# A change to a kernel

A Trainium2 kernel in raw Bass. Each change is traced through the code before it is run; then its result is given, and at the end why.

## The kernel

This version passes the check below. Parts that the changes do not touch are left out, as marked.

~~~python
from contextlib import ExitStack
import concourse.bass as bass
from concourse import mybir
F32 = mybir.dt.float32
F32R = mybir.dt.float32r
BF16 = mybir.dt.bfloat16
I32 = mybir.dt.int32
U32 = mybir.dt.uint32
U8 = mybir.dt.uint8
ALU = mybir.AluOpType
ACT = mybir.ActivationFunctionType
AX = mybir.AxisListType
P = 128
EPS = 1e-5
MASKED = -float(2**104)
TURN = 4
class Stage:
    def __init__(self, eng, name, shift):
        self.eng, self.reg = eng, eng.alloc_register(name)
        eng.reg_mov(self.reg, TURN + shift + 1)
    def number(self, j):
        return j.at + 1 if j.turn is None else self.eng.snap(self.reg)
    def begin(self, j):
        if j.turn is not None:
            self.eng.reg_add(self.reg, self.reg, 1)
class Count:
    def __init__(self, at, turn=None):
        self.at, self.turn = at, turn
    def plus(self, n):
        return Count(self.at + n, self.turn)
    def times(self, factor, more=0):
        if self.turn is None:
            return factor * self.at + more
        return self.turn * (factor * TURN) + (factor * self.at + more)
    def rounds(self, slots):
        if self.turn is None:
            return self.at // slots
        return self.turn * (TURN // slots) + self.at // slots
    def slot(self, slots):
        return self.at % slots
    def at_least(self, n):
        least = self.at if self.turn is None else TURN + self.at
        assert self.turn is None or least >= n
        return least >= n
    def within(self, n):
        return self.turn is not None or 0 <= self.at < n
def loop_end(last):
    return (last - 4) // TURN * TURN
def run(eng, first, last, body, loop_from=TURN):
    loop_to = loop_end(last)
    for n in range(first, loop_from):
        body(Count(n))
    with eng.Fori(loop_from // TURN, loop_to // TURN) as turn:
        for at in range(TURN):
            body(Count(at, turn))
    for n in range(loop_to, last):
        body(Count(n))
def build(nc, x, ctx, mask, g_attn, g_ffn, w_gate, w_exp, b_exp, out):
    B, S, D = x.shape
    M = ctx.shape[1]
    E = w_gate.shape[1]
    N = B * S
    KC = D // P
    MC = 3
    MP = M // MC
    MAIN = MP // 16 * 16
    ME = M + M % 2
    SE, MG = S + E, ME + E
    QUAD = S // 32 * 32
    HALF = D // 2
    KS = KC - 1
    SCALE = 1.0 / float(D) ** 0.5
    REGION = 4096
    TILES = (N + E * (P - 1)) // P
    TAIL = loop_end(B + 2)
    SNAP = TAIL - 2
    EARLY = -(-(SNAP * S - E * (P - 1)) // P) // TURN * TURN
    NO_TOKEN = N
    LIST = E * REGION + P
    FILL = 64
# ... lines 81 to 83 left out
    mid = nc.dram_tensor("mid_rows", (N + 1, D), F32, kind="Internal").ap()
    lst = nc.dram_tensor("token_list", (LIST, 4), F32, kind="Internal").ap()
    with ExitStack() as stack:
        def sb(name, shape, dt=F32):
            return stack.enter_context(nc.sbuf_tensor(name, shape, dt))
        def ps(name):
            return stack.enter_context(nc.psum_tensor(name, [P, 512], F32))
        def sem(name):
            return stack.enter_context(nc.semaphore(name))
        ident = sb("ident", [P, P])
        ones_bf = sb("ones_bf", [P, P], BF16)
        before = sb("before", [P, P], BF16)
# ... lines 96 to 103 left out
        tile_no = sb("tile_no", [1, TILES - EARLY, E])
        tile_row = sb("tile_row", [1, TILES - EARLY])
        zeros = sb("zeros", [1, P])
        w_raw = sb("w_raw", [P, 2, D])
        w_hi = sb("w_hi", [P, E * KC * D], F32R)
        w_lo = sb("w_lo", [P, E * KC * D], F32R)
        late = w_lo[:, (B - 2) * D:B * D]
        unused = late[:, 0:FILL * 4].bitcast(F32).rearrange("p (f c) -> p f c", c=4)
        ones = late[:, FILL * 4:FILL * 4 + P].bitcast(F32)
        mask_u8 = late[0:B, D:D + 128].bitcast(U8)[:, 0:M]
        wg_sb = sb("wg_sb", [P, KC, E])
        wg_mid = sb("wg_mid", [P, KC, E])
        b_part = [sb(f"b_part{i}", [E * KC, P], BF16) for i in range(3)]
        b_rows = sb("b_rows", [P, D], BF16)
        mask_add = sb("mask_add", [P, M], BF16)
        wg_part = sb("wg_part", [P, E])
        any_valid = sb("any_valid", [B, 1])
        any_diag = sb("any_diag", [B, B])
        gate_in = sb("gate_in", [P, 2])
        gate_th = sb("gate_th", [P, 2])
        gv = sb("gv", [P, B])
        x_sb = sb("x_sb", [S, 4, D])
        ctx_sb = sb("ctx_sb", [P, 4, MC, SE + D])
        xn = sb("xn", [S, D])
        xnT_hi = sb("xnT_hi", [P, KS, SE], F32R)
        xnT_lo = sb("xnT_lo", [P, KS, SE], F32R)
        xnT_full = sb("xnT_full", [P, SE])
        ctxT_hi = sb("ctxT_hi", [P, KS, MG], F32R)
        ctxT_lo = sb("ctxT_lo", [P, KS, MG], F32R)
        ctxT_full = sb("ctxT_full", [P, MG])
        pr = sb("pr", [SE, M])
        x2 = sb("x2", [S, 2, D])
        b_raw, b_rest = x2[0:E * KC, 1, 0:P], [x2[0:E * KC, 1, (i + 1) * P:(i + 2) * P] for i in range(2)]
        st1 = sb("st1", [S, 2, 6])
        mv1 = sb("mv1", [S, 2, 2])
        ve1 = sb("ve1", [S, 2, 2])
        ln1 = sb("ln1", [S, 2, 2])
        st2 = sb("st2", [S, 2, 6])
        mv2 = sb("mv2", [S, 2, 2])
# ... lines 143 to 189 left out
        ctx_ps = [ps("ctx_ps0"), ps("ctx_ps1")]
        score_ps = [ps("score_ps0"), ps("score_ps1")]
        read_both = stack.enter_context(nc.psum_tensor("read_both", [P, 1024], F32))
# ... lines 193 to 199 left out
        wg_sum_ps = small_ps[:, 320:320 + E]
        count_ps = prob_ps[0:1, KC * S:KC * S + E]
        row_ps = ctx_ps
        y_ps = score_ps
        gate_ld, wg_ld, b_ld, mask_ld = sem("gate_ld"), sem("wg_ld"), sem("b_ld"), sem("mask_ld")
        w_ld = [sem(f"w_ld{i}") for i in range(2)]
        w_hi_ok, w_lo_ok = sem("w_hi_ok"), sem("w_lo_ok")
        x_ld = [sem(f"x_ld{i}") for i in range(4)]
        ctx_ld = [sem(f"ctx_ld{i}") for i in range(4)]
        fill_st, zero_st, b_mv = sem("fill_st"), sem("zero_st"), sem("b_mv")
        mid_st = [sem(f"mid_st{i}") for i in range(2)]
        list_st = [sem(f"list_st{i}") for i in range(4)]
        list_ld = [sem(f"list_ld{i}") for i in range(4)]
        row_ld = [sem(f"row_ld{i}") for i in range(4)]
        out_st = [sem(f"out_st{i}") for i in range(4)]
        const = sem("const")
        pick_ok, pad_ok = sem("pick_ok"), sem("pad_ok")
        mask_clear, b_clear, ident_ok, select_ok = sem("mask_clear"), sem("b_clear"), sem("ident_ok"), sem("select_ok")
        fill_ok, zero_ok, mask_ok, b_ok = sem("fill_ok"), sem("zero_ok"), sem("mask_ok"), sem("b_ok")
        set_dve, any_ok, valid_mm, th_ok, gv_ok = (sem(n) for n in ("set_dve", "any_ok", "valid_mm", "th_ok", "gv_ok"))
        st1_ok, mv1_ok, ve1_ok, rs1_ok, nm1_ok, xn_ok = (
            sem(n) for n in ("st1_ok", "mv1_ok", "ve1_ok", "rs1_ok", "nm1_ok", "xn_ok"))
        xnT_mm, xnT_ok = sem("xnT_mm"), sem("xnT_ok")
        ctxT_mm = sem("ctxT_mm")
        ctxT_hi_ok, ctxT_ok = sem("ctxT_hi_ok"), sem("ctxT_ok")
        xnT_hi_ok, xnT_full_ok, ctxT_full_ok = sem("xnT_hi_ok"), sem("xnT_full_ok"), sem("ctxT_full_ok")
        score_mm, max_ok, nbias_ok, pr_ok = sem("score_mm"), sem("max_ok"), sem("nbias_ok"), sem("pr_ok")
        prT_mm, prT_ok, read_mm = sem("prT_mm"), sem("prT_ok"), sem("read_mm")
        rinv_ok, rscale_ok, x2_ok = sem("rinv_ok"), sem("rscale_ok"), sem("x2_ok")
        st2_ok, mv2_ok, ve2_ok, rs2_ok, id_ok = (
            sem(n) for n in ("st2_ok", "mv2_ok", "ve2_ok", "rs2_ok", "id_ok"))
        wg_part_ok, wg_mm, wg_ok = sem("wg_part_ok"), sem("wg_mm"), sem("wg_ok")
        std_ok, lgx_ok, lg_ok, gr_ok = sem("std_ok"), sem("lgx_ok"), sem("lg_ok"), sem("gr_ok")
        lmax_ok, lsh_ok, lsum_ok, key_ok, kmax_ok, hot_ok = (
            sem(n) for n in ("lmax_ok", "lsh_ok", "lsum_ok", "key_ok", "kmax_ok", "hot_ok"))
# ... lines 235 to 241 left out
        CONSTS = 14
        block = stack.enter_context(nc.Block())
        def make_map(eng, step, ok, late, part):
            tiles = TILES - EARLY if late else EARLY
            first = EARLY if late else 0
# ... lines 247 to 263 left out
            else:
# ... lines 265 to 270 left out
                eng.tensor_scalar(tile_expert[:, first:first + tiles], t_exp[:, 0:tiles], float(E - 1), None,
                                  ALU.min).then_inc(ok, 1)
                if not late:
                    step(eng.tensor_scalar(cum_cut[:, 1:E + 1], cum[:, :], float(EARLY), None, ALU.min))
                    eng.tensor_tensor(done[:, 0:E], cum_cut[:, 1:E + 1], cum_cut[:, 0:E], ALU.subtract).then_inc(ok, 1)
        @block.sync
        def _(sp):
            def load(j):
                sp.dma_start(x_sb[:, j.slot(4), :], x_rows[bass.ds(j.times(S), S), :]).then_inc(x_ld[j.slot(4)], 16)
                rows_of = ctx[bass.ds(j.times(1), 1), :, :].rearrange("o (p c) d -> p (o c) d", c=MC)
                sp.dma_start(ctx_sb[0:MAIN, j.slot(4), :, SE:], rows_of[0:MAIN, :, :]).then_inc(ctx_ld[j.slot(4)], 16)
                sp.dma_start(ctx_sb[MAIN:MP, j.slot(4), :, SE:], rows_of[MAIN:MP, :, :]).then_inc(ctx_ld[j.slot(4)], 16)
            def load_w(w):
                sp.dma_start(w_raw[:, w.slot(2), :], w_exp[bass.ds(w.times(P), P), :]).then_inc(w_ld[w.slot(2)], 16)
            load(Count(0))
            load(Count(1))
            sp.dma_start(b_raw, b_exp.rearrange("e (c f) -> (e c) f", f=P)).then_inc(b_ld, 16)
            load_w(Count(0))
            load(Count(2))
            load(Count(3))
            load_w(Count(1))
            sp.wait_ge(fill_ok, 2)
            sp.dma_start(lst[0:E * REGION, :].rearrange("(p n r) c -> p n (r c)", p=P, r=FILL),
                         unused[:, :, :].rearrange("p (n r) c -> p n (r c)", n=1).to_broadcast([P, E * REGION // (P * FILL), FILL * 4])
                         ).then_inc(fill_st, 16)
            sp.dma_start(lst[E * REGION:LIST, :], unused[:, 0, :]).then_inc(fill_st, 16)
            sp.wait_ge(zero_ok, 1)
            sp.dma_start(mid[N:N + 1, :].rearrange("o (k p) -> o k p", p=P),
                         zeros[:, :].rearrange("o (k p) -> o k p", k=1).to_broadcast([1, KC, P])).then_inc(zero_st, 16)
            sp.wait_ge(b_clear, 1)
            for i in range(3):
                sp.wait_ge(b_ok, (1, 3, 5)[i])
                sp.dma_start(b_rows[i * E:(i + 1) * E, :].rearrange("e (k p) -> e k p", p=P), b_part[i][:, :]
                             ).then_inc(b_mv, 16)
            def batch(i):
                if i.plus(2).within(B):
                    sp.wait_ge(w_lo_ok, i.times(1, 1))
                    load_w(i.plus(2))
                sp.wait_ge(x2_ok, i.times(1, 1))
                sp.dma_start(mid[bass.ds(i.times(S), S), :], x2[:, i.slot(2), :]).then_inc(mid_st[i.slot(2)], 16)
                if i.plus(4).within(B):
                    load(i.plus(4))
            run(sp, 0, B - 2, batch)
            def load_list(t):
                base = sp.value_load(tile_base[0:1, bass.ds(t.times(1), 1)], min_val=0, max_val=LIST - P)
                if t.at_least(4):
                    sp.wait_ge(take_ok, t.times(1, -3))
                sp.dma_start(li[:, bass.ds(t.times(1), 1), :].rearrange("p o c -> p (o c)"), lst[bass.ds(base, P), :]
                             ).then_inc(list_ld[t.slot(4)], 16)
            for s in range(4):
                sp.wait_ge(list_st[s], 16 * ((SNAP - s + 3) // 4))
            sp.wait_ge(early_map_ok, 2)
            for t in range(4):
                load_list(Count(t))
# ... lines 325 to 328 left out
            for s in range(2):
                sp.wait_ge(mid_st[s], 16 * (B // 2))
            for s in range(4):
                sp.wait_ge(list_st[s], 16 * (B // 4))
            sp.wait_ge(late_map_ok, 2)
            run(sp, EARLY, TILES, load_list, loop_from=EARLY)
            for s in range(4):
                sp.wait_ge(out_st[s], 16 * ((TILES - s + 3) // 4))
        @block.gpsimd
        def _(pool):
# ... lines 339 to 342 left out
                               pattern=[[-1, P]], channel_multiplier=1).then_inc(ident_ok, 1)
            pool.memset(ones[:, :], 1.0).then_inc(const, 1)
            pool.memset(half[:, :], -0.5).then_inc(const, 1)
            pool.memset(eps[:, :], EPS).then_inc(const, 1)
            pool.memset(minus[:, :], -1.0).then_inc(const, 1)
            pool.memset(ones_bf[:, :], 1.0).then_inc(const, 1)
            if ME > M:
                pool.memset(ctxT_hi[:, :, M:ME].bitcast(F32), 0.0).then_inc(pad_ok, 1)
                pool.memset(ctxT_lo[:, :, M:ME].bitcast(F32), 0.0).then_inc(pad_ok, 1)
                pool.memset(ctxT_full[:, M:ME], 0.0).then_inc(pad_ok, 1)
            pool.wait_ge(const, 5)
            filing = Stage(pool, "filing", -2)
            gathering = Stage(pool, "gathering", 4)
            scattering = Stage(pool, "scattering", 0)
            def split(w):
                pool.tensor_tensor(w_lo[:, bass.ds(w.times(D), D)], w_raw[:, w.slot(2), :],
                                   w_hi[:, bass.ds(w.times(D), D)].bitcast(F32), ALU.subtract).then_inc(w_lo_ok, 1)
            def stats1(j):
                a = j.slot(2)
                if j.at_least(2):
                    pool.wait_ge(xn_ok, j.times(1, -1))
                pool.wait_ge(mv1_ok, j.times(1, 1))
# ... lines 365 to 374 left out
            def name(j):
                b = j.slot(4)
                if j.at_least(4):
                    pool.wait_ge(list_st[b], j.rounds(4) * 16)
                pool.tensor_copy(pay[:, b, 0:1], token_ids[0:S, bass.ds(j.times(1), 1)]).then_inc(id_ok, 1)
            def stats2(j):
                a, b = j.slot(2), j.slot(4)
# ... lines 382 to 385 left out
                if w.within(B):
                    pool.wait_ge(w_ld[w.slot(2)], w.rounds(2) * 16 + 16)
                    pool.wait_ge(w_hi_ok, w.times(1, 1))
                pool.wait_ge(ve2_ok, j.times(1, 1))
# ... lines 390 to 392 left out
            def file(j):
                now = filing.number(j)
                pool.wait_ge(pos_ok, now)
                pool.wait_ge(scale_ok, now)
                filing.begin(j)
                pool.indirect_dma_start(lst, bass.IndirectOffsetOnAxis(pos[:, j.slot(4):j.slot(4) + 1], 0),
                                        pay[:, j.slot(4), :], None).then_inc(list_st[j.slot(4)], 16)
# ... lines 400 to 420 left out
            def late_constants():
                pool.memset(b_rows[:, :], 0.0).then_inc(b_clear, 1)
                pool.memset(b_pick[:, :, :], 0.0).then_inc(pick_ok, 1)
                for i in range(3):
                    pool.wait_ge(pick_ok, i + 1)
                    pool.affine_select(out=b_pick[:, :, :], in_=b_pick[:, :, :], compare_op=ALU.not_equal, fill=1.0,
                                       base=-E * i, pattern=[[-1, E], [0, P]], channel_multiplier=1).then_inc(pick_ok, 1)
                pool.memset(unused[:, :, :], 0.0).then_inc(fill_ok, 1)
                pool.wait_ge(fill_ok, 1)
                pool.memset(unused[:, :, 0:1], float(NO_TOKEN)).then_inc(fill_ok, 1)
# ... lines 431 to 452 left out
            def gather(t):
# ... lines 454 to 465 left out
                pool.indirect_dma_start(rows[:, b, :], None, source,
                                        bass.IndirectOffsetOnAxis(take[:, b:b + 1], 0)).then_inc(row_ld[b], 16)
            def scatter(t):
                b = t.slot(4)
                now = scattering.number(t)
                pool.wait_ge(put_ok, now)
                pool.wait_ge(y_ok, now)
                scattering.begin(t)
                pool.indirect_dma_start(out, bass.IndirectOffsetOnAxis(put[:, b:b + 1], 0), res[:, b, :], None,
                                        bounds_check=N - 1, oob_is_err=False).then_inc(out_st[b], 16)
            def tile(i):
                if i.plus(4).within(TILES):
                    gather(i.plus(4))
                if i.within(TILES):
                    scatter(i)
            def batch_and_tiles(i):
                batch(i)
                at = i.at if i.turn is None else 0
                if at == B - 2:
                    tile(Count(-4))
                    tile(Count(-3))
                if at == B:
                    tile(Count(-1))
                    tile(Count(0))
# ... lines 490 to 495 left out
        def _(act):
            act.dma_start(mask_u8[:, :], mask).then_inc(mask_ld, 16)
            act.dma_start(wg_sb[:, :, :], w_gate.rearrange("(k p) e -> p k e", p=P)).then_inc(wg_ld, 16)
            act.dma_start(gate_in[:, 0:1], g_attn.rearrange("(a b) -> a b", a=1).to_broadcast([P, 1])).then_inc(gate_ld, 16)
            act.dma_start(gate_in[:, 1:2], g_ffn.rearrange("(a b) -> a b", a=1).to_broadcast([P, 1])).then_inc(gate_ld, 16)
            def gates():
                act.wait_ge(gate_ld, 32)
                act.activation(gate_th[:, :], gate_in[:, :], ACT.Tanh).then_inc(th_ok, 1)
            def ctx_part(j, k):
                act.wait_ge(ctxT_mm, j.times(4, k + 1))
                if k == 0 and j.at_least(1):
                    act.wait_ge(score_mm, j.times(1))
                if k < KS:
                    act.activation(ctxT_hi[:, k, 0:M], ctx_ps[k % 2][:, 0:M], ACT.Copy).then_inc(ctxT_hi_ok, 1)
                else:
                    act.activation(ctxT_full[:, 0:M], ctx_ps[k % 2][:, 0:M], ACT.Copy).then_inc(ctxT_full_ok, 1)
            def tile(t):
                act.wait_ge(rnT_mm, t.times(1, 1))
                if t.at_least(2):
                    act.wait_ge(y_mm, t.times(1, -1))
                act.activation(rnT_hi[:, t.slot(2), :], row_ps[t.slot(2)][:, :], ACT.Copy).then_inc(rnT_hi_ok, 1)
            def weights(j):
                a = j.slot(2)
                act.wait_ge(nbias_ok, j.times(1, 1))
                if j.at_least(1):
                    act.wait_ge(prT_mm, j.times(1))
                if j.at_least(2):
                    act.wait_ge(rinv_ok, j.times(1, -1))
                act.wait_ge(gr_ok, j.times(1, 1))
                act.activation(pr[0:S, :], score_ps[a][0:S, 0:M], ACT.Exp, bias=nbias[:, a:a + 1], scale=SCALE,
                               accum_out=psum_row[:, a:a + 1]).then_inc(pr_ok, 1)
            def router_rows(j):
                act.wait_ge(max_ok, j.times(1, 1))
                act.wait_ge(lgx_ok, j.times(1, 1))
                if j.at_least(1):
                    act.wait_ge(prT_mm, j.times(1))
                act.activation(pr[QUAD:SE, :], score_ps[j.slot(2)][QUAD:SE, 0:M], ACT.Copy).then_inc(gr_ok, 1)
            def turned_weights(j):
                act.wait_ge(prT_mm, j.times(1, 1))
                if j.at_least(4):
                    act.wait_ge(read_mm, j.times(1, -3))
                act.activation(ctx_sb[0:MP, j.slot(4), :, 0:SE],
                               prob_ps[0:MP, 0:MC * SE].rearrange("p (c s) -> p c s", c=MC), ACT.Copy).then_inc(prT_ok, 1)
            def turned_x(j):
                act.wait_ge(xnT_mm, j.times(1, 1))
                if j.at_least(1):
                    act.wait_ge(score_mm, j.times(1))
                act.activation(xnT_hi[:, :, 0:S], xT_ps[:, 0:KS * S].rearrange("p (k s) -> p k s", k=KS),
                               ACT.Copy).then_inc(xnT_hi_ok, 1)
            def apply1(j):
                a = j.slot(2)
                act.wait_ge(nm1_ok, j.times(1, 1))
                if j.at_least(1):
                    act.wait_ge(xnT_mm, j.times(1))
                act.activation(xn[:, :], x_sb[:, j.slot(4), :], ACT.Identity, bias=ln1[:, a, 1:2],
                               scale=ln1[:, a, 0:1]).then_inc(xn_ok, 1)
            def batch(i):
# ... lines 553 to 574 left out
                if at == B:
                    tile(Count(1))
                if soon.within(B):
                    if at != -2:
                        turned_x(soon)
                    ctx_part(soon, 2)
                if ahead.within(B):
                    act.wait_ge(w_ld[ahead.slot(2)], ahead.rounds(2) * 16 + 16)
                if soon.within(B):
                    ctx_part(soon, 3)
                    if at == -2:
                        turned_x(soon)
                        gates()
                if ahead.within(B):
                    if at == B - 2:
                        turned_weights(ahead)
                    else:
                        router_rows(ahead)
                    act.activation(w_hi[:, bass.ds(ahead.times(D), D)], w_raw[:, ahead.slot(2), :], ACT.Copy
                                   ).then_inc(w_hi_ok, 1)
                    if at != B - 2:
# ... lines 596 to 599 left out
        def _(dve):
# ... lines 601 to 608 left out
            def stats1(j):
                a = j.slot(2)
                dve.wait_ge(x_ld[j.slot(4)], j.rounds(4) * 16 + 16)
                dve.bn_stats(st1[:, a, :], x_sb[:, j.slot(4), :]).then_inc(st1_ok, 1)
            def aggregate1(j):
                a = j.slot(2)
                now = aggregating1.number(j)
                if j.at_least(2):
                    dve.wait_ge(nm1_ok, j.times(1, -1))
                dve.wait_ge(st1_ok, now)
                aggregating1.begin(j)
                dve.bn_aggr(mv1[:, a, :], st1[:, a, :]).then_inc(mv1_ok, 1)
            def sum_router():
                dve.wait_ge(wg_ld, 16)
                dve.tensor_reduce(wg_part[:, :], wg_sb[:, :, :].rearrange("p k e -> p e k"), AX.X, ALU.add).then_inc(wg_part_ok, 1)
            def mark_valid():
                dve.wait_ge(ident_ok, 2)
                dve.tensor_copy(ident_bf[:, :], ident[:, :]).then_inc(select_ok, 1)
                dve.wait_ge(mask_ok, 2)
                dve.tensor_scalar(any_diag[:, :], ident[0:B, 0:B], any_valid[:, :], None, ALU.mult).then_inc(any_ok, 1)
            def which_valid():
                dve.wait_ge(valid_mm, 1)
                dve.wait_ge(th_ok, 1)
                dve.tensor_scalar(gv[:, :], valid_ps, gate_th[:, 0:1], None, ALU.mult).then_inc(gv_ok, 1)
            def center_router():
                dve.wait_ge(wg_mm, 1)
                dve.scalar_tensor_tensor(wg_mid[:, :, :], wg_sum_ps.rearrange("p (o e) -> p o e", o=1).to_broadcast([P, KC, E]),
                                         -1.0 / D, wg_sb[:, :, :], ALU.mult, ALU.add).then_inc(wg_ok, 1)
                dve.wait_ge(wg_ok, 1)
                dve.tensor_copy(xnT_hi[:, :, S:SE], wg_mid[:, 0:KS, :]).then_inc(wg_ok, 1)
                dve.tensor_copy(ctxT_hi[:, :, ME:MG], wg_mid[:, 0:KS, :]).then_inc(wg_ok, 1)
                dve.wait_ge(wg_ok, 3)
                dve.tensor_tensor(xnT_lo[:, :, S:SE], wg_mid[:, 0:KS, :], xnT_hi[:, :, S:SE].bitcast(F32), ALU.subtract
                                  ).then_inc(wg_ok, 1)
                dve.tensor_tensor(ctxT_lo[:, :, ME:MG], wg_mid[:, 0:KS, :], xnT_hi[:, :, S:SE].bitcast(F32), ALU.subtract
                                  ).then_inc(wg_ok, 1)
                dve.tensor_copy(xnT_full[:, S:SE], wg_mid[:, KS, :]).then_inc(wg_ok, 1)
                dve.tensor_copy(ctxT_full[:, ME:MG], wg_mid[:, KS, :]).then_inc(wg_ok, 1)
            def split_biases():
                dve.wait_ge(b_ld, 16)
                dve.tensor_copy(b_part[0][:, :], b_raw).then_inc(b_ok, 1)
                dve.wait_ge(b_ok, 1)
                dve.tensor_tensor(b_rest[0], b_raw, b_part[0][:, :], ALU.subtract).then_inc(b_ok, 1)
                dve.wait_ge(b_ok, 2)
                dve.tensor_copy(b_part[1][:, :], b_rest[0]).then_inc(b_ok, 1)
                dve.wait_ge(b_ok, 3)
                dve.tensor_tensor(b_rest[1], b_rest[0], b_part[1][:, :], ALU.subtract).then_inc(b_ok, 1)
                dve.wait_ge(b_ok, 4)
                dve.tensor_copy(b_part[2][:, :], b_rest[1]).then_inc(b_ok, 1)
                dve.wait_ge(gv_ok, 1)
                dve.wait_ge(const, CONSTS)
                dve.wait_ge(acc_ok, 1)
            def residual(j):
                a = j.slot(2)
                if j.at_least(2):
                    dve.wait_ge(mid_st[a], j.rounds(2) * 16)
                dve.wait_ge(rscale_ok, j.times(1, 1))
                dve.wait_ge(read_mm, j.times(1, 1))
                dve.scalar_tensor_tensor(x2[:, a, :], read_ps, rscale[:, a:a + 1], x_sb[:, j.slot(4), :],
                                         ALU.mult, ALU.add).then_inc(x2_ok, 1)
            def x_logits(j):
                dve.wait_ge(std_ok, j.times(1, 1))
                dve.tensor_scalar(lgx[:, j.slot(2), :], score_ps[j.slot(2)][0:S, ME:MG], std1[:, j.slot(4), :], None, ALU.mult
                                  ).then_inc(lgx_ok, 1)
            def logits(j):
                a = j.slot(2)
                dve.wait_ge(lgx_ok, j.times(1, 1))
                dve.scalar_tensor_tensor(lg[:, a, :], pg_ps, rscale[:, a:a + 1], lgx[:, a, :], ALU.mult, ALU.add
                                         ).then_inc(lg_ok, 1)
            def stats2(j):
                dve.wait_ge(x2_ok, j.times(1, 1))
                dve.bn_stats(st2[:, j.slot(2), :], x2[:, j.slot(2), :]).then_inc(st2_ok, 1)
            def aggregate2(j):
                now = aggregating2.number(j)
                if j.at_least(2):
                    dve.wait_ge(rs2_ok, j.times(1, -1))
                dve.wait_ge(st2_ok, now)
                aggregating2.begin(j)
                dve.bn_aggr(mv2[:, j.slot(2), :], st2[:, j.slot(2), :]).then_inc(mv2_ok, 1)
            def choose(j, part):
# ... lines 689 to 692 left out
                elif part == 1:
                    dve.wait_ge(lmax_ok, j.times(1, 1))
                    if j.at_least(2):
                        dve.wait_ge(lsum_ok, j.times(1, -1))
                    dve.tensor_scalar(lsh[:, a, :], lg[:, a, :], lmax[:, :], None, ALU.subtract).then_inc(lsh_ok, 1)
                elif part == 2:
                    dve.wait_ge(lsh_ok, j.times(1, 1))
# ... lines 700 to 722 left out
            def take_rows(t):
                dve.wait_ge(list_ld[t.slot(4)], t.rounds(4) * 16 + 16)
                if t.at_least(4):
                    dve.wait_ge(row_ld[t.slot(4)], t.rounds(4) * 16)
                dve.tensor_copy(take[:, t.slot(4):t.slot(4) + 1],
                                li[:, bass.ds(t.times(1), 1), 0:1].rearrange("p o c -> p (o c)")).then_inc(take_ok, 1)
            def tile(i):
                t = i.plus(4)
                if t.within(TILES):
                    take_rows(t)
                t = i.plus(1)
                if t.within(TILES):
                    dve.wait_ge(rnT_mm, t.times(1, 1))
                    if t.at_least(2):
                        dve.wait_ge(y_mm, t.times(1, -1))
                    dve.wait_ge(rnT_hi_ok, t.times(1, 1))
                    dve.tensor_tensor(rnT_lo[:, t.slot(2), :], row_ps[t.slot(2)][:, :],
                                      rnT_hi[:, t.slot(2), :].bitcast(F32), ALU.subtract).then_inc(rnT_ok, 1)
                t = i.plus(2)
                if t.within(TILES):
                    dve.wait_ge(row_ld[t.slot(4)], t.rounds(4) * 16 + 16)
                    if t.at_least(2):
                        dve.wait_ge(rnT_mm, t.times(1, -1))
                    dve.tensor_scalar(rn[:, t.slot(2), :], rows[:, t.slot(4), :],
                                      li[:, bass.ds(t.times(1), 1), 3:4].rearrange("p o c -> p (o c)"),
                                      li[:, bass.ds(t.times(1), 1), 2:3].rearrange("p o c -> p (o c)"),
                                      ALU.subtract, ALU.mult).then_inc(rn_ok, 1)
                t = i
                if t.within(TILES):
                    b = t.slot(4)
                    if t.at_least(4):
                        dve.wait_ge(out_st[b], t.rounds(4) * 16)
                    dve.tensor_copy(put[:, b:b + 1], li[:, bass.ds(t.times(1), 1), 0:1].rearrange("p o c -> p (o c)")
                                    ).then_inc(put_ok, 1)
                    dve.wait_ge(y_mm, t.times(1, 1))
                    dve.scalar_tensor_tensor(res[:, b, :], y_ps[t.slot(2)][:, :],
                                             li[:, bass.ds(t.times(1), 1), 1:2].rearrange("p o c -> p (o c)"),
                                             rows[:, b, :], ALU.mult, ALU.add).then_inc(y_ok, 1)
            early_steps, late_steps = [0], [0]
            def early_step(ins):
                early_steps[0] += 1
                ins.then_inc(early_map_step, 1)
                dve.wait_ge(early_map_step, early_steps[0])
            def late_step(ins):
                late_steps[0] += 1
                ins.then_inc(late_map_step, 1)
                dve.wait_ge(late_map_step, late_steps[0])
            def read_counts(late):
                dve.wait_ge(count_mm, late + 1)
                dve.wait_ge(prT_ok, B if late else TAIL + 1)
                dve.tensor_scalar(cnt_i[:, :], count_ps, float(P - 1) if late else 0.0, None, ALU.add
                                  ).then_inc(count_ok, 1)
                dve.wait_ge(count_ok, 2 * late + 1)
                dve.tensor_scalar(til_i[:, :], cnt_i[:, :], 7, None, ALU.arith_shift_right).then_inc(count_ok, 1)
            def batch_and_tiles(i):
# ... lines 778 to 783 left out
                    for part in range(2, 6):
                        make_map(dve, early_step, early_map_ok, 0, part)
                if at == B - 2:
                    tile(Count(-4))
                    tile(Count(-3))
                if at == B:
                    tile(Count(0))
            def low_part(j, k):
                dve.wait_ge(ctxT_hi_ok, j.times(KS, k + 1))
                dve.tensor_tensor(ctxT_lo[:, k, 0:M], ctx_ps[k % 2][:, 0:M], ctxT_hi[:, k, 0:M].bitcast(F32), ALU.subtract
                                  ).then_inc(ctxT_ok, 1)
            def greatest(j):
                a = j.slot(2)
                dve.wait_ge(score_mm, j.times(1, 1))
                dve.tensor_reduce(nmax[:, a:a + 1], score_ps[a][0:S, 0:M], AX.X, ALU.max, negate=True
                                  ).then_inc(max_ok, 1)
            def exp_bias(j):
                a = j.slot(2)
                dve.wait_ge(max_ok, j.times(1, 1))
                if j.at_least(2):
                    dve.wait_ge(pr_ok, j.times(1, -1))
                dve.tensor_scalar(nbias[:, a:a + 1], nmax[:, a:a + 1], SCALE, None, ALU.mult).then_inc(nbias_ok, 1)
# ... lines 806 to 875 left out
            def turned_x(j):
                dve.wait_ge(xnT_hi_ok, j.times(1, 1))
                dve.tensor_tensor(xnT_lo[:, :, 0:S], xT_ps[:, 0:KS * S].rearrange("p (k s) -> p k s", k=KS),
                                  xnT_hi[:, :, 0:S].bitcast(F32), ALU.subtract).then_inc(xnT_ok, 1)
                dve.tensor_copy(xnT_full[:, 0:S], xT_ps[:, KS * S:KC * S]).then_inc(xnT_full_ok, 1)
            run(dve, -3, B + 2, batch_and_tiles)
            for n in range(2, 2 * TURN):
# ... lines 883 to 886 left out
                    dve.wait_ge(early_map_ok, 3)
                if n < 7:
                    make_map(dve, late_step, late_map_ok, 1, n - 1)
            run(dve, 2 * TURN, TILES, tile, loop_from=2 * TURN)
        @block.tensor
        def _(pe):
            def ctx_turn(j, k):
                if k == 0:
                    pe.wait_ge(ctx_ld[j.slot(4)], j.rounds(4) * 32 + 32)
                if k >= 2:
                    pe.wait_ge(ctxT_ok, j.times(KS, k - 1))
                elif k == 1 and j.at_least(1):
                    pe.wait_ge(ctxT_full_ok, j.times(1))
                elif j.at_least(1):
                    pe.wait_ge(ctxT_ok, j.times(KS))
                for c in range(MC):
                    last = pe.transpose(ctx_ps[k % 2][:, c * MP:(c + 1) * MP],
                                        ctx_sb[0:MP, j.slot(4), c, SE + k * P:SE + (k + 1) * P], ident[0:MP, 0:MP])
                    if c == MC - 1:
                        last.then_inc(ctxT_mm, 1)
            def x_turn(j):
                pe.wait_ge(xn_ok, j.times(1, 1))
                for k in range(KC):
                    last = pe.transpose(xT_ps[:, k * S:(k + 1) * S], xn[:, k * P:(k + 1) * P],
                                        ident[0:S, 0:S])
                last.then_inc(xnT_mm, 1)
            def scores(j):
                a = j.slot(2)
                pe.wait_ge(xnT_ok, j.times(1, 1))
                pe.wait_ge(xnT_full_ok, j.times(1, 1))
                pe.wait_ge(ctxT_ok, j.times(KS, KS))
                pe.wait_ge(ctxT_full_ok, j.times(1, 1))
                for k in range(KS):
                    pe.matmul(score_ps[a][0:SE, 0:MG], xnT_hi[:, k, :], ctxT_hi[:, k, :], start=(k == 0), stop=False)
                    pe.matmul(score_ps[a][0:SE, 0:MG], xnT_lo[:, k, :], ctxT_hi[:, k, :], start=False, stop=False)
                    pe.matmul(score_ps[a][0:SE, 0:MG], xnT_hi[:, k, :], ctxT_lo[:, k, :], start=False, stop=False)
                pe.matmul(score_ps[a][0:SE, 0:MG], xnT_full[:, :], ctxT_full[:, :], start=False, stop=False)
                pe.matmul(score_ps[a][0:S, 0:M], ident_bf[:, bass.ds(j.times(1), 1)].to_broadcast([P, S]), mask_add[:, :],
                          start=False, stop=True).then_inc(score_mm, 1)
            def turn_weights(j):
                pe.wait_ge(pr_ok, j.times(1, 1))
                for c in range(MC):
                    last = pe.transpose(prob_ps[0:MP, c * SE:(c + 1) * SE], pr[:, c * MP:(c + 1) * MP],
                                        ident[0:SE, 0:SE])
                last.then_inc(prT_mm, 1)
            def ranks(j):
                a = j.slot(2)
                pe.wait_ge(hot_ok, j.times(1, 1))
                pe.wait_ge(acc_ok, j.times(1, 1))
                pe.matmul(rank_ps, ones_bf[:, 0:S], acc[:, :], start=True, stop=False)
                pe.matmul(rank_ps, before[0:S, 0:S], hot[:, a, :], start=False, stop=True).then_inc(rank_mm, 1)
            def read_out(j, c):
                a = j.slot(2)
                if c == 0:
                    pe.wait_ge(prT_ok, j.times(1, 1))
                    if j.at_least(1):
                        pe.wait_ge(x2_ok, j.times(1))
                        pe.wait_ge(lg_ok, j.times(1))
                turned = ctx_sb[0:MP, j.slot(4), c, :]
                pe.matmul(read_a, turned[:, 0:S], turned[:, S:SE + HALF], start=(c == 0), stop=(c == MC - 1))
                last = pe.matmul(read_b, turned[:, 0:S], turned[:, SE + HALF:], start=(c == 0), stop=(c == MC - 1))
                if c == MC - 1:
                    last.then_inc(read_mm, 1)
            def expert_of(t):
                return pe.value_load(tile_expert[0:1, bass.ds(t.times(1), 1)], min_val=0, max_val=E - 1)
            def tile(i):
                expert = expert_of(i) if i.within(TILES) else None
                turn_rows(i.plus(1))
                products(i, expert)
            def turn_rows(t):
                if t.within(TILES):
                    a = t.slot(2)
                    pe.wait_ge(rn_ok, t.times(1, 1))
                    if t.at_least(2):
                        pe.wait_ge(rnT_ok, t.times(1, -1))
                    for k in range(KC):
                        last = pe.transpose(row_ps[a][:, k * P:(k + 1) * P], rn[:, a, k * P:(k + 1) * P], ident[:, :])
                    last.then_inc(rnT_mm, 1)
            def products(t, expert, then=None):
                if t.within(TILES):
# ... lines 967 to 980 left out
                    pe.matmul(y_ps[a][:, :], b_pick[:, bass.ds(expert, 1), :].rearrange("q o p -> q (o p)"), b_rows[:, :],
                              start=False, stop=True).then_inc(y_mm, 1)
            def count():
                pe.matmul(count_ps, ones_bf[0:S, 0:1], acc[0:S, :], start=True, stop=True).then_inc(count_mm, 1)
            def last_turns():
                ranks(Count(B - 2))
                turn_rows(Count(1))
            def batch(i):
# ... lines 989 to 999 left out
                if at == -1:
                    pe.wait_ge(select_ok, 1)
                    pe.wait_ge(mask_ok, 2)
                    pe.wait_ge(wg_ok, 7)
                    if ME > M:
                        pe.wait_ge(pad_ok, 3)
                if at == -1:
                    ctx_turn(turned, 0)
                    ctx_turn(turned, 1)
                if at == B - 2:
                    pe.wait_ge(xnT_ok, B)
                    pe.wait_ge(xnT_full_ok, B)
                    turn_weights(now)
                if scored.within(B):
# ... lines 1014 to 1030 left out
                if i.plus(-2).within(B) and at != B:
                    ranks(i.plus(-2))
                if now.within(B) and at < B - 2:
                    read_out(now, 0)
                if at == B - 1:
                    tile(Count(-1))
                if at == TAIL:
                    pe.wait_ge(count_ok, 1)
                if turned.within(B):
                    if at != -2:
                        x_turn(turned)
                    ctx_turn(turned, 2)
                    ctx_turn(turned, 3)
                    if at == -2:
                        x_turn(turned)
                        valid_sum()
                if at == B - 2:
                    read_out(now, 2)
                    turn_weights(scored)
                if now.within(B) and at < B - 2:
                    read_out(now, 1)
                if now.within(B) and at < B - 2:
                    read_out(now, 2)
            def router_sum():
                pe.wait_ge(const, 1)
                pe.wait_ge(wg_part_ok, 1)
                pe.matmul(wg_sum_ps, ones[:, :], wg_part[:, :], start=True, stop=True).then_inc(wg_mm, 1)
            def valid_sum():
                pe.wait_ge(any_ok, 1)
                pe.matmul(valid_ps, ones[0:B, :], any_diag[:, :], start=True, stop=True).then_inc(valid_mm, 1)
            pe.wait_ge(ident_ok, 2)
            for n in range(-2, 0):
# ... lines 1063 to 1073 left out
_INS = ["x", "ctx_2048", "mask_BxS2_bk0", "g_xattn", "g_ffn", "L0_ffn_Wg", "L0_ffn_W", "L0_ffn_b"]
def kernel(**inputs):
    import numpy as _np
    import concourse.bacc as _bacc
    from concourse import mybir as _mybir
    from concourse.bass_utils import run_bass_kernel_spmd as _run
    nc = _bacc.Bacc("TRN2", target_bir_lowering=False, num_devices=1)
    arrays, args = {}, []
    for name in _INS:
        a = _np.ascontiguousarray(inputs[name])
        if name == "L0_ffn_W":
            a = a.reshape(-1, a.shape[-1])
        arrays[f"in_{name}"] = a
        args.append(nc.dram_tensor(f"in_{name}", a.shape, _mybir.dt.from_np(a.dtype), kind="ExternalInput").ap())
    b, s, d = inputs["x"].shape
    out = nc.dram_tensor("out_rows", (b * s, d), _mybir.dt.float32, kind="ExternalOutput").ap()
    build(nc, *args, out)
    r = _run(nc, [arrays], core_ids=[0])
    return r.results[0]["out_rows"].reshape(b, s, d)
~~~

## The check

Each version is built for the chip and then run in the instruction-level simulator with its race detector on. The run must end, and the outputs must be finite and agree with the reference within bounds. A version can fail by a data race, a semaphore race, a deadlock, NaN or inf, wrong values, a read of memory that it has not written, or a refusal by the build. The simulator fills memory that was never written with NaN and refuses most reads of bytes that still belong to an earlier tile.

## Change 1, to the kernel above

~~~diff
--- before.py
+++ after.py
@@ -55,7 +55,7 @@
             body(Count(at, turn))
     for n in range(loop_to, last):
         body(Count(n))
-def build(nc, x, ctx, mask, g_attn, g_ffn, w_gate, w_exp, b_exp, out):
+def build(nc, x, ctx, ctx_t, mask, g_attn, g_ffn, w_gate, w_exp, b_exp, out):
     B, S, D = x.shape
     M = ctx.shape[1]
     E = w_gate.shape[1]
@@ -110,6 +110,7 @@
         late = w_lo[:, (B - 2) * D:B * D]
         unused = late[:, 0:FILL * 4].bitcast(F32).rearrange("p (f c) -> p f c", c=4)
         ones = late[:, FILL * 4:FILL * 4 + P].bitcast(F32)
+        any_diag = late[0:B, D + 128:D + 128 + B].bitcast(F32)
         mask_u8 = late[0:B, D:D + 128].bitcast(U8)[:, 0:M]
         wg_sb = sb("wg_sb", [P, KC, E])
         wg_mid = sb("wg_mid", [P, KC, E])
@@ -118,7 +119,6 @@
         mask_add = sb("mask_add", [P, M], BF16)
         wg_part = sb("wg_part", [P, E])
         any_valid = sb("any_valid", [B, 1])
-        any_diag = sb("any_diag", [B, B])
         gate_in = sb("gate_in", [P, 2])
         gate_th = sb("gate_th", [P, 2])
         gv = sb("gv", [P, B])
@@ -130,7 +130,7 @@
         xnT_full = sb("xnT_full", [P, SE])
         ctxT_hi = sb("ctxT_hi", [P, KS, MG], F32R)
         ctxT_lo = sb("ctxT_lo", [P, KS, MG], F32R)
-        ctxT_full = sb("ctxT_full", [P, MG])
+        ctxT_full = sb("ctxT_full", [P, 4, MG])
         pr = sb("pr", [SE, M])
         x2 = sb("x2", [S, 2, D])
         b_raw, b_rest = x2[0:E * KC, 1, 0:P], [x2[0:E * KC, 1, (i + 1) * P:(i + 2) * P] for i in range(2)]
@@ -206,6 +206,7 @@
         w_hi_ok, w_lo_ok = sem("w_hi_ok"), sem("w_lo_ok")
         x_ld = [sem(f"x_ld{i}") for i in range(4)]
         ctx_ld = [sem(f"ctx_ld{i}") for i in range(4)]
+        ctxT_ld = [sem(f"ctxT_ld{i}") for i in range(4)]
         fill_st, zero_st, b_mv = sem("fill_st"), sem("zero_st"), sem("b_mv")
         mid_st = [sem(f"mid_st{i}") for i in range(2)]
         list_st = [sem(f"list_st{i}") for i in range(4)]
@@ -222,7 +223,7 @@
         xnT_mm, xnT_ok = sem("xnT_mm"), sem("xnT_ok")
         ctxT_mm = sem("ctxT_mm")
         ctxT_hi_ok, ctxT_ok = sem("ctxT_hi_ok"), sem("ctxT_ok")
-        xnT_hi_ok, xnT_full_ok, ctxT_full_ok = sem("xnT_hi_ok"), sem("xnT_full_ok"), sem("ctxT_full_ok")
+        xnT_hi_ok, xnT_full_ok = sem("xnT_hi_ok"), sem("xnT_full_ok")
         score_mm, max_ok, nbias_ok, pr_ok = sem("score_mm"), sem("max_ok"), sem("nbias_ok"), sem("pr_ok")
         prT_mm, prT_ok, read_mm = sem("prT_mm"), sem("prT_ok"), sem("read_mm")
         rinv_ok, rscale_ok, x2_ok = sem("rinv_ok"), sem("rscale_ok"), sem("x2_ok")
@@ -280,14 +281,21 @@
                 rows_of = ctx[bass.ds(j.times(1), 1), :, :].rearrange("o (p c) d -> p (o c) d", c=MC)
                 sp.dma_start(ctx_sb[0:MAIN, j.slot(4), :, SE:], rows_of[0:MAIN, :, :]).then_inc(ctx_ld[j.slot(4)], 16)
                 sp.dma_start(ctx_sb[MAIN:MP, j.slot(4), :, SE:], rows_of[MAIN:MP, :, :]).then_inc(ctx_ld[j.slot(4)], 16)
+            def load_turned(j):
+                sp.dma_start(ctxT_full[:, j.slot(4), 0:M], ctx_t[bass.ds(j.times(1), 1), :, :].rearrange("o d m -> (o d) m")
+                             ).then_inc(ctxT_ld[j.slot(4)], 16)
             def load_w(w):
                 sp.dma_start(w_raw[:, w.slot(2), :], w_exp[bass.ds(w.times(P), P), :]).then_inc(w_ld[w.slot(2)], 16)
             load(Count(0))
+            load_turned(Count(0))
             load(Count(1))
+            load_turned(Count(1))
             sp.dma_start(b_raw, b_exp.rearrange("e (c f) -> (e c) f", f=P)).then_inc(b_ld, 16)
             load_w(Count(0))
             load(Count(2))
+            load_turned(Count(2))
             load(Count(3))
+            load_turned(Count(3))
             load_w(Count(1))
             sp.wait_ge(fill_ok, 2)
             sp.dma_start(lst[0:E * REGION, :].rearrange("(p n r) c -> p n (r c)", p=P, r=FILL),
@@ -310,6 +318,8 @@
                 sp.dma_start(mid[bass.ds(i.times(S), S), :], x2[:, i.slot(2), :]).then_inc(mid_st[i.slot(2)], 16)
                 if i.plus(4).within(B):
                     load(i.plus(4))
+                    sp.wait_ge(score_mm, i.times(1, 1))
+                    load_turned(i.plus(4))
             run(sp, 0, B - 2, batch)
             def load_list(t):
                 base = sp.value_load(tile_base[0:1, bass.ds(t.times(1), 1)], min_val=0, max_val=LIST - P)
@@ -349,7 +359,7 @@
             if ME > M:
                 pool.memset(ctxT_hi[:, :, M:ME].bitcast(F32), 0.0).then_inc(pad_ok, 1)
                 pool.memset(ctxT_lo[:, :, M:ME].bitcast(F32), 0.0).then_inc(pad_ok, 1)
-                pool.memset(ctxT_full[:, M:ME], 0.0).then_inc(pad_ok, 1)
+                pool.memset(ctxT_full[:, :, M:ME], 0.0).then_inc(pad_ok, 1)
             pool.wait_ge(const, 5)
             filing = Stage(pool, "filing", -2)
             gathering = Stage(pool, "gathering", 4)
@@ -502,13 +512,10 @@
                 act.wait_ge(gate_ld, 32)
                 act.activation(gate_th[:, :], gate_in[:, :], ACT.Tanh).then_inc(th_ok, 1)
             def ctx_part(j, k):
-                act.wait_ge(ctxT_mm, j.times(4, k + 1))
+                act.wait_ge(ctxT_mm, j.times(KS, k + 1))
                 if k == 0 and j.at_least(1):
                     act.wait_ge(score_mm, j.times(1))
-                if k < KS:
-                    act.activation(ctxT_hi[:, k, 0:M], ctx_ps[k % 2][:, 0:M], ACT.Copy).then_inc(ctxT_hi_ok, 1)
-                else:
-                    act.activation(ctxT_full[:, 0:M], ctx_ps[k % 2][:, 0:M], ACT.Copy).then_inc(ctxT_full_ok, 1)
+                act.activation(ctxT_hi[:, k, 0:M], ctx_ps[(j.at + k) % 2][:, 0:M], ACT.Copy).then_inc(ctxT_hi_ok, 1)
             def tile(t):
                 act.wait_ge(rnT_mm, t.times(1, 1))
                 if t.at_least(2):
@@ -581,7 +588,6 @@
                 if ahead.within(B):
                     act.wait_ge(w_ld[ahead.slot(2)], ahead.rounds(2) * 16 + 16)
                 if soon.within(B):
-                    ctx_part(soon, 3)
                     if at == -2:
                         turned_x(soon)
                         gates()
@@ -643,7 +649,8 @@
                 dve.tensor_tensor(ctxT_lo[:, :, ME:MG], wg_mid[:, 0:KS, :], xnT_hi[:, :, S:SE].bitcast(F32), ALU.subtract
                                   ).then_inc(wg_ok, 1)
                 dve.tensor_copy(xnT_full[:, S:SE], wg_mid[:, KS, :]).then_inc(wg_ok, 1)
-                dve.tensor_copy(ctxT_full[:, ME:MG], wg_mid[:, KS, :]).then_inc(wg_ok, 1)
+                dve.tensor_copy(ctxT_full[:, :, ME:MG], wg_mid[:, KS, :].rearrange("p (f e) -> p f e", f=1).to_broadcast([P, 4, E])
+                                ).then_inc(wg_ok, 1)
             def split_biases():
                 dve.wait_ge(b_ld, 16)
                 dve.tensor_copy(b_part[0][:, :], b_raw).then_inc(b_ok, 1)
@@ -790,7 +797,7 @@
                     tile(Count(0))
             def low_part(j, k):
                 dve.wait_ge(ctxT_hi_ok, j.times(KS, k + 1))
-                dve.tensor_tensor(ctxT_lo[:, k, 0:M], ctx_ps[k % 2][:, 0:M], ctxT_hi[:, k, 0:M].bitcast(F32), ALU.subtract
+                dve.tensor_tensor(ctxT_lo[:, k, 0:M], ctx_ps[(j.at + k) % 2][:, 0:M], ctxT_hi[:, k, 0:M].bitcast(F32), ALU.subtract
                                   ).then_inc(ctxT_ok, 1)
             def greatest(j):
                 a = j.slot(2)
@@ -893,14 +900,10 @@
             def ctx_turn(j, k):
                 if k == 0:
                     pe.wait_ge(ctx_ld[j.slot(4)], j.rounds(4) * 32 + 32)
-                if k >= 2:
+                if k >= 2 or j.at_least(1):
                     pe.wait_ge(ctxT_ok, j.times(KS, k - 1))
-                elif k == 1 and j.at_least(1):
-                    pe.wait_ge(ctxT_full_ok, j.times(1))
-                elif j.at_least(1):
-                    pe.wait_ge(ctxT_ok, j.times(KS))
                 for c in range(MC):
-                    last = pe.transpose(ctx_ps[k % 2][:, c * MP:(c + 1) * MP],
+                    last = pe.transpose(ctx_ps[(j.at + k) % 2][:, c * MP:(c + 1) * MP],
                                         ctx_sb[0:MP, j.slot(4), c, SE + k * P:SE + (k + 1) * P], ident[0:MP, 0:MP])
                     if c == MC - 1:
                         last.then_inc(ctxT_mm, 1)
@@ -915,12 +918,12 @@
                 pe.wait_ge(xnT_ok, j.times(1, 1))
                 pe.wait_ge(xnT_full_ok, j.times(1, 1))
                 pe.wait_ge(ctxT_ok, j.times(KS, KS))
-                pe.wait_ge(ctxT_full_ok, j.times(1, 1))
+                pe.wait_ge(ctxT_ld[j.slot(4)], j.rounds(4) * 16 + 16)
                 for k in range(KS):
                     pe.matmul(score_ps[a][0:SE, 0:MG], xnT_hi[:, k, :], ctxT_hi[:, k, :], start=(k == 0), stop=False)
                     pe.matmul(score_ps[a][0:SE, 0:MG], xnT_lo[:, k, :], ctxT_hi[:, k, :], start=False, stop=False)
                     pe.matmul(score_ps[a][0:SE, 0:MG], xnT_hi[:, k, :], ctxT_lo[:, k, :], start=False, stop=False)
-                pe.matmul(score_ps[a][0:SE, 0:MG], xnT_full[:, :], ctxT_full[:, :], start=False, stop=False)
+                pe.matmul(score_ps[a][0:SE, 0:MG], xnT_full[:, :], ctxT_full[:, j.slot(4), :], start=False, stop=False)
                 pe.matmul(score_ps[a][0:S, 0:M], ident_bf[:, bass.ds(j.times(1), 1)].to_broadcast([P, S]), mask_add[:, :],
                           start=False, stop=True).then_inc(score_mm, 1)
             def turn_weights(j):
@@ -1040,7 +1043,6 @@
                     if at != -2:
                         x_turn(turned)
                     ctx_turn(turned, 2)
-                    ctx_turn(turned, 3)
                     if at == -2:
                         x_turn(turned)
                         valid_sum()
@@ -1085,6 +1087,11 @@
             a = a.reshape(-1, a.shape[-1])
         arrays[f"in_{name}"] = a
         args.append(nc.dram_tensor(f"in_{name}", a.shape, _mybir.dt.from_np(a.dtype), kind="ExternalInput").ap())
+        if name == "ctx_2048":
+            last = a[:, :, a.shape[2] - 128:].reshape(a.shape[0], a.shape[1] // 3, 3, 128).transpose(0, 3, 2, 1)
+            last = _np.ascontiguousarray(last.reshape(a.shape[0], 128, a.shape[1]))
+            arrays["in_ctx_turned"] = last
+            args.append(nc.dram_tensor("in_ctx_turned", last.shape, _mybir.dt.from_np(last.dtype), kind="ExternalInput").ap())
     b, s, d = inputs["x"].shape
     out = nc.dram_tensor("out_rows", (b * s, d), _mybir.dt.float32, kind="ExternalOutput").ap()
     build(nc, *args, out)
~~~

### Trace

1. The hunks, in order:
 - `build` gains `ctx_t`, placed between `ctx` and `mask`.
 - `any_diag` moves from its own tensor to `late[0:B, D + 128:D + 128 + B]`, inside `w_lo`.
 - `ctxT_full` grows from [P, MG] to [P, 4, MG].
 - Semaphores `ctxT_ld[0..3]` are added and `ctxT_full_ok` is dropped.
 - SP gains `load_turned`: four calls at the start, then one per batch behind a `score_mm` wait.
 - The pool memset of `ctxT_full` and the DVE router copy into it cover four slots.
 - ACT `ctx_part` counts by KS, loses its k = 3 branch and uses bank `(j.at + k) % 2`; `low_part` uses the same bank.
 - PE `ctx_turn` has a new wait and bank and no k = 3 call. `scores` waits on `ctxT_ld` and reads one slot.
 - The host builds `in_ctx_turned`.

2. Sizes. `row_ps[a][:, k * P:(k + 1) * P]` fits one 512-column bank, and ACT's old calls ended at k = 3, so KC = 4, D = 512, KS = 3. `split` for w below B fills `w_lo`, of E*KC slices, so B = E*KC.

3. Argument order. `_INS` gives x, then `ctx_2048`; the new append follows directly, then the mask. That matches `build(nc, x, ctx, ctx_t, mask, ...)`.

4. Does the host layout equal the old transposes? Old: column c*MP + p of `ctx_ps` held `ctx_sb[p, slot, c, SE + 384 + d]`, and `"o (p c) d -> p (o c) d"` makes that context row 3p + c. Host: `reshape(B, MP, 3, 128).transpose(0, 3, 2, 1)` gives [b, d, c, p], flattened to column c*MP + p from row 3p + c, features D-128 onward. They agree. The value is the same fp32 number, without the trip through PSUM.

5. The DMA operands. Destination `ctxT_full[:, slot, 0:M]` is [128, M]; the source with o = 1 is [128, M], each row contiguous. Both are fp32, so there is no cast on the SP queue, and partitions come from dim 0.

6. Who writes `ctxT_full` before the first read? Columns 0:M come from DMA, M:ME from the pool memset over all four slots, ME:MG from DVE over all four. These ranges are disjoint. PE waits `wg_ok` 7 and `pad_ok` 3 at batch -1. The `wg_ok` count is still 1 + 2 + 2 + 2 = 7, since the broadcast copy increments once, and `pad_ok` still reaches 3. The exact place of `scores(0)` is in left-out lines, but `xnT_full[:, S:SE]` and the pad columns of `ctxT_hi` need the same waits. The broadcast source is [P, E] viewed as [P, 1, E] and repeated 4 times, which matches the [P, 4, E] output.

7. Slot reuse. Slot 0: `load_turned(4)` is issued at i = 0 after `score_mm >= 1`, which the last matmul of `scores(0)` raises. The Trainium skill's TensorE page says matmuls complete in program order, so the earlier read of `ctxT_full[:, 0, :]` is finished. For i = 5 the wait is 6, slot 1. The last call is i = B - 5, loading B - 1. Could SP block for ever on it? The preceding `x2_ok` wait for i already needs batch i's scores, so no new cycle appears.

8. Count of `ctxT_ld`. j = 0..3 wait for 16 each; j = 4 waits 1*16 + 16 = 32. The second load into a slot starts only after `scores(j)`, hence after PE's wait for 16. Two loads are never in flight on one semaphore, which is the condition the DMA page sets. In the loop, `rounds(4)` is turn + at // 4, consistent.

9. Banks. With n = 3j + k, 3j has the parity of j, so `(j.at + k) % 2` is n % 2, and TURN = 4 keeps `at` of the same parity as j. Writes alternate: (0,0) bank 0, (0,1) bank 1, (0,2) bank 0, (1,0) bank 1, (1,1) bank 0.

10. PE wait before bank reuse. Turn n overwrites turn n - 2 and needs `ctxT_ok >= n - 1`; the code gives `j.times(KS, k - 1)` = 3j + k - 1 = n - 1. Checks: (0,2) waits 1; (1,0) waits 2, so (0,1) is drained; (1,1) waits 3; (4,0) waits 11. For (0,0) and (0,1) no wait is needed. Does `ctxT_ok` cover ACT's read too? `low_part` waits `ctxT_hi_ok` of the same turn, so yes.

11. ACT's side. One `ctxT_mm` increment per turn, three per batch; the wait 3j + k + 1 is exact. At k = 0 it still waits `score_mm >= j` before `ctxT_hi` is overwritten; `ctxT_lo` follows through `ctxT_hi_ok`.

12. Waits that left. PE's old k = 0 wait was `ctxT_ok >= 3j`, later than now, so the new one cannot add a cycle there; k = 1 now waits 3j, which the old k = 0 already required. `row_ps` aliases `ctx_ps`: `turn_rows(Count(0))` runs at batch B - 1. The last context turns are drained by `ctxT_ok >= 3B` in `scores(B - 1)`. That call's line is left out, but `turn_weights(scored)` at B - 2 follows it, so the reuse is ordered. Whether left-out lines of `batch` or elsewhere name `ctxT_full_ok` or assume four turns cannot be read.

13. `any_diag` in `late`. It covers columns 640 to 640 + B of 1024. `unused` takes 0:256, `ones` 256:384, `mask_u8` 512:640: disjoint. DVE writes it in `mark_valid`; PE reads it after `any_ok` 1. Does `split(B - 1)` overwrite it too soon? `valid_mm` feeds `which_valid` on DVE, then `gv_ok`, on which DVE waits in `split_biases`; the pool's later `split` waits on `w_hi_ok` and `ve2_ok` of far later batches, downstream of that. The view is fp32, as is `ones`, so the matmul types match.

14. Space. Per partition, growth is 12*MG bytes less 4*B. With M at most 384, that is about 3 to 5 KiB. The `w_hi` and `w_lo` pair is large and the kernel may be near its limit; moving `any_diag` hints at that. Tensor lines are left out and E, S and M are not given, so the total cannot be formed.

15. Weighing. No printed line shows a fault. The riskiest new access is the DMA into `ctxT_full[:, j.slot(4), 0:M]`, closed by `sp.wait_ge(score_mm, i.times(1, 1))` on reuse and by PE's `ctxT_ld` wait on the read. The remaining doubt is SBUF space, then unseen lines. The forecast is a pass.

Verdict before the run: it passes the check (chance of passing: 85 in 100).

### Result

The version passed the check. It also gave the right result on a Trainium2 chip.

## Why change 1 passed

A near version deadlocked:

~~~text
DeadlockException: Deadlock detected!
simulate(): machine quiescent with 14 timeline(s) still parked — deadlock:
  Core 0: ACT waits for PE, PE waits for DVE, DVE waits for ACT.
  The program has branches, so an instruction said to be still to come may never run.
  Core 0: ACT is stuck at I-1449 (Activation, kernel.py:518): ctxT_mm (Sem165) is 6 and must be >= 7. PE I-3351 (Matmult, kernel.py:906) would add 1, but comes 19 instructions after I-3330, where PE is stuck; 29 more instructions would add to it.
  Core 0: PE is stuck at I-3330 (EventSemaphore, just before kernel.py:923)
~~~

From that version to this one:

~~~diff
--- before.py
+++ after.py
@@ -513,5 +513,5 @@
                 act.activation(gate_th[:, :], gate_in[:, :], ACT.Tanh).then_inc(th_ok, 1)
             def ctx_part(j, k):
-                act.wait_ge(ctxT_mm, j.times(4, k + 1))
+                act.wait_ge(ctxT_mm, j.times(KS, k + 1))
                 if k == 0 and j.at_least(1):
                     act.wait_ge(score_mm, j.times(1))
~~~

Dropping the k = 3 turn leaves three `ctxT_mm` increments per batch, so every wait on that semaphore must be rescaled. The only printed wait on it is in `ctx_part`, where `act.wait_ge(ctxT_mm, j.times(KS, k + 1))` asks for exactly 3j + k + 1. The rule comes from the code: `last.then_inc(ctxT_mm, 1)` fires once per `ctx_turn`.

The near version keeps `j.times(4, k + 1)`. At j = 0 both forms agree. At j = 1 the old form asks for 5, 6 and 7. Two batches supply only 6, so k = 0 and k = 1 merely wait one turn too long, and k = 2 needs the first turn of batch 2. The message shows this: `ctxT_mm` "is 6 and must be >= 7".

That seventh increment lies behind I-3330, where PE is parked; the message puts it 19 instructions later. Likely the parked wait is in `scores(1)`, `pe.wait_ge(ctxT_ok, j.times(KS, KS))`, which needs 6. DVE's `low_part` cannot give the sixth before `ctxT_hi_ok` reaches 6, and ACT's stuck activation would raise that. This fits the printed cycle of ACT, PE and DVE. With KS the last wait of batch 1 is 6, already met.

The trace in hindsight. The forecast was right. Step 11 decided it: one increment per turn, three per batch, "the wait 3j + k + 1 is exact". The near version's message confirms that count at j = 1, k = 2.



Step 14 could form no total because tensor lines and E, S and M are missing, and its "3 to 5 KiB" has a guessed lower end; the accepted build settles the space doubt. Step 12 left open whether unseen lines still name `ctxT_full_ok` or assume four turns; the completed run settles that for this version. Steps 6, 12 and 13 leaned in part on left-out lines for where `scores` is called and when `split(B - 1)` runs; the pass and the right chip result agree with them.

To carry over. When a change alters how many increments a loop makes per trip, recompute the multiplier in every wait on that semaphore and test it on the second trip, since the old and new factors agree on trip 0.
